# A change to a kernel

A Trainium2 kernel in Tile. Each change is traced through the code before it is run; then its result is given, and at the end why.

## The inputs

From the reference program:

~~~python
kernel_name = 'mk_gnn_resnorm_d1_gnn_r8_5393a1'
~~~

The reference program's inputs, by name, type and shape:

~~~text
x: float32 [6250, 128]
src: int32 [206250]
dst: int32 [206250]
edge_attr_32: float32 [206250, 32]
edge_attr_32_n2: float32 [206250, 32]
edge_weight: float32 [206250]
L0_gnn_rad_W1: float32 [32, 128]
L0_gnn_rad_b1: float32 [128]
L0_gnn_rad_W2: float32 [128, 128]
L0_gnn_rad_b2: float32 [128]
L0_gnn_sph_W1: float32 [32, 128]
L0_gnn_sph_b1: float32 [128]
L0_gnn_sph_W2: float32 [128, 128]
L0_gnn_sph_b2: float32 [128]
L0_gnn_Wq: float32 [128, 128]
L0_gnn_Wk: float32 [128, 128]
L0_gnn_Wv: float32 [128, 128]
~~~

## The kernel

This version passes the check below. Parts that the changes do not touch are left out, as marked.

~~~python
import math
from contextlib import ExitStack
import numpy as np
import concourse.bass as bass
import concourse.tile as tile
from concourse import mybir
from concourse.bass import ds
from concourse.masks import make_identity
from concourse._compat import with_exitstack
F32 = mybir.dt.float32
BF16 = mybir.dt.bfloat16
U8 = mybir.dt.uint8
I32 = mybir.dt.int32
AF = mybir.ActivationFunctionType
OP = mybir.AluOpType
AX = mybir.AxisListType
PSUM = bass.MemoryType.PSUM
DRAM = bass.MemoryType.DRAM
SP = mybir.EngineType.SP
ACT = mybir.EngineType.Activation
WAIT = mybir.DependencyInfo(mybir.DependencyClass.Sync, mybir.DependencyReason.DATA)
P = 128
N = 6250
D = 128
HEADS = 8
HD = D // HEADS
R = 32
E = 206250
GT = 16
QT = 4
NQ = GT // QT
NG = math.ceil(E / (P * GT))
NT = NG * GT
EG = P * GT
EQ = P * QT
QUADS = math.ceil(E / EQ)
PAIRS = math.ceil(NG / 2)
NB = math.ceil(N / P)
NBC = 7
ROWS = (NB + 1) * P
W = 32
LB = 4
ROW_BYTES = 2 * D * 4
XQ = 8
SOON = 24
MSGS = 10
ACTS = 8
RING = 16
ROW_TILES = 60
ROW_FIRST = 8
ROW_LAST = 401
ROW_LEAD = 6
ROW_ACT = 68
ROW_LOAD = 6
ROW_CARRY = 2
ROW_UNITS = {SP: 32, ACT: 32}
XU = 4
WRITE_LAG = 3
READY_LAG = 2
MAGIC = float(0x5f3759df)
ROW_SEMS = 8
CHECK = 20
XL = 3
X_FREE = 2
X_OLD = 10
FEATS_OLD = 5
NEIGHBORS = 16.0
EPS = 1e-5
SCALE = 1.0 / (math.sqrt(HD) * NEIGHBORS)
@with_exitstack
def gnn_kernel(ctx, tc, x, src, dst, weight, edges, rad_W1, rad_b1, rad_W2, rad_b2,
               sph_W1, sph_b1, sph_W2, sph_b2, Wq, Wk, Wv, out):
    nc = tc.nc
    const = ctx.enter_context(tc.tile_pool(name="const", bufs=1))
    dram = ctx.enter_context(tc.tile_pool(name="dram", bufs=1, space=DRAM))
    kv_tab = dram.tile([NB * P, 2 * D], F32, name="kv_tab")
    rel_lin = dram.tile([2, PAIRS, GT, P], BF16, name="rel_lin")
    rel_pair = dram.tile([PAIRS, NQ, NQ, 2, EQ], BF16, name="rel_pair")
    acc = dram.tile([ROWS, D], F32, name="acc")
    wkv = const.tile([P, 2 * D], F32, name="wkv")
    wq = const.tile([P, D], F32, name="wq")
    dst_i = const.tile([P, NT], I32, name="dst_i")
    src_i = const.tile([P, NT], I32, name="src_i")
    src_x = const.tile([P, math.ceil(XQ / NQ) * GT], I32, name="src_x")
    src_s = const.tile([P, SOON * QT], I32, name="src_s")
    scale = const.tile([P, NT], F32, name="scale")
    w1 = const.tile([P, D], F32, name="w1")
    w2 = const.tile([P, 2, D], F32, name="w2")
    b1 = const.tile([P, 2], F32, name="b1")
    b2 = const.tile([P, 2], F32, name="b2")
    bsum = const.tile([P, 1], F32, name="bsum")
    brow = const.tile([P, QT, D], BF16, name="brow")
    onesb = const.tile([P, P], BF16, name="onesb")
    ident = const.tile([P, P], F32, name="ident")
    col = const.tile([P, P], F32, name="col")
    row = const.tile([P, 1], F32, name="row")
    roww = const.tile([P, 1], F32, name="roww")
    ones = const.tile([P, P], F32, name="ones")
    eps = const.tile([P, 1], F32, name="eps")
    rel = const.tile([P, NT], F32, name="rel")
    gb_i = const.tile([1, NG], I32, name="gb_i")
    off = const.tile([P, NG, NQ], F32, name="off")
    rowq = const.tile([P, NG], F32, name="rowq")
    rowp = const.tile([P, NG], F32, name="rowp")
    gb = const.tile([P, NG], F32, name="gb")
    step = const.tile([P, NG - 1], F32, name="step")
    ends = const.tile([P, 8], F32, name="ends")
    general = const.tile([1, 1], I32, name="general")
    gp = ctx.enter_context(tc.tile_pool(name="group", bufs=2))
    ep = ctx.enter_context(tc.tile_pool(name="edge", bufs=2))
    acts = [ep.tile([P, EQ], F32, name=f"act_{n}", bufs=1) for n in range(ACTS)]
    aux = ctx.enter_context(tc.tile_pool(name="aux", bufs=1, space=PSUM))
    side = aux.tile([P, QT * P], F32, name="side")
    colp, rowwp = side[:, :P], side[:, P:P + 1]
    alphas = side[:, 2 * P:2 * P + QT * HEADS].rearrange("p (t h) -> p t h", h=HEADS)
    def quad_of(name, bufs, width=D):
        return ep.tile([P, QT, width], F32, name=name, bufs=bufs)
    def gather(o, table, index):
        return nc.gpsimd.indirect_dma_start(
            out=o, out_offset=None, in_=table,
            in_offset=bass.IndirectOffsetOnAxis(ap=index, axis=0))
    order = [g * NQ + j for g in range(NG) for j in (0, 2, 1, 3) if g * NQ + j < QUADS]
    row_at = [ROW_FIRST + (n + 1) * (ROW_LAST - ROW_FIRST) // ROW_TILES for n in range(ROW_TILES)]
    row_quads = {order[i] for i in row_at}
    row_of = {}
    row_done = {}
# ... lines 127 to 131 left out
    row_sems = [tc.alloc_semaphore(f"rows_{n}") for n in range(ROW_SEMS)]
    row_count = [0] * ROW_SEMS
    kv_sems = [tc.alloc_semaphore(f"kv_{n}") for n in range(RING + 1)]
    kv_count = [0] * (RING + 1)
    kv_done = {}
    def next_rows(engine, n, loads=True):
        left = rows_left[engine]
        n = min(n, owed[engine])
        while n > 0 and left and (loads or left[0][0] == 1):
            cost, issue = left.pop(0)
            issue()
            n -= cost
            owed[engine] -= cost
    r_of = {}
    feats_of, relb_of, act_of, kv_of, hot_of, hotT_of, x_of, q_of, msg_of = ({} for _ in range(9))
    po_of, part_of, to_of, tot_of, xT_of, y0_of, kq_of, pick_of, pq_of, pw_of = ({} for _ in range(10))
    def gathers(q, mark=None):
        kv = quad_of("kv", RING, 2 * D)
        at = len(kv_done) % RING
        for t in range(QT - 1 if q in row_quads else QT):
# ... lines 152 to 159 left out
            if mark is not None:
                tc.add_manual_dep(o.ins, mark.ins.name, WAIT, reason="no gather ahead of TensorE")
        kv_of[q] = kv
        kv_done[q] = kv_sems[at], kv_count[at]
    def open_tile(k, at_i):
# ... lines 165 to 167 left out
        def rows_by(engine, name, a, b):
            regs = {}
            def load(e, m):
                regs.update(zip(range(e, e + m), nc.values_load_multi_w_load_instructions(
                    at_i[q % P:q % P + 1, q // P, e:e + m], engines=(name,), min_val=0,
                    max_val=(N - 1) * ROW_BYTES,
                    skip_runtime_bounds_check_because="senders are nodes")[1]))
            def row(p):
                o = engine.dma_start(row_of[q][p:p + 1, 0, :].bitcast(U8),
                                     table[:, ds(regs.pop(p), ROW_BYTES)])
                tc.no_tile_sem_insts.add(o.ins.name)
                tc.add_to_no_dep_group(f"rows_{q}", o.ins)
                o.then_inc(row_sems[k % ROW_SEMS], 16)
                row_count[k % ROW_SEMS] += 16
                row_done[q] = row_sems[k % ROW_SEMS], row_count[k % ROW_SEMS]
                row_issued[q] = row_issued.get(q, 0) + 1
# ... lines 184 to 188 left out
            rows_left[name] += items
            return sum(cost for cost, _ in items)
        n = P - ROW_ACT
        row_open.append({SP: rows_by(nc.sync, SP, 0, n), ACT: rows_by(nc.scalar, ACT, n, P)})
    def load_rows(i, at_i):
        tiles = min(max((i - ROW_FIRST + ROW_LEAD) * ROW_TILES / (ROW_LAST - ROW_FIRST), 0), ROW_TILES)
        while len(row_open) < math.ceil(tiles):
            open_tile(len(row_open), at_i)
        for engine in owed:
            due = sum(min(max(tiles - k, 0), 1) * work[engine] for k, work in enumerate(row_open))
            owed[engine] += math.ceil(due) - row_dealt[engine]
            row_dealt[engine] = math.ceil(due)
        next_rows(SP, owed[SP])
        next_rows(ACT, owed[ACT] - (ROW_CARRY if tiles < ROW_TILES else 0))
    def kv_parts(q, t):
        if q not in row_quads:
            return [(t, kv_of[q][:, t, :])]
        return [(slice(0, QT - 1), kv_of[q][:, :QT - 1, :]), (slice(QT - 1, QT), row_of[q])]
    def pair_of(u):
        return range(2 * u, min(2 * u + 2, NG))
    def load_feats(u, mark=None):
        pair = pair_of(u)
        feats = gp.tile([P, 2, EG // 2], F32, name="feats")
        for g in pair:
            feats_of[g] = feats[:, g - pair[0], :]
        o = nc.sync.dma_start(feats[:, :len(pair), :],
                              edges[pair[0]:pair[-1] + 1].rearrange("g p e -> p g e"))
        if mark is not None:
            tc.add_manual_dep(o.ins, mark.ins.name, WAIT, reason="one signal of TensorE a quad")
    def quads_in(g):
        return min(NQ, QUADS - g * NQ)
    def load_rel(u, pool, bufs):
        pair = pair_of(u)
        n = len(pair) * EQ
        relb = pool.tile([P, 2 * EQ], BF16, name="relb", bufs=bufs)
        for g in pair:
            relb_of[g] = relb[:, (g - pair[0]) * EQ:(g - pair[0] + 1) * EQ]
        r = rel_pair[u].rearrange("j n h e -> (j n) (h e)")[:, :n]
        nc.sync.dma_start(relb[:, :n], r[:, None, :].to_broadcast([NQ * NQ, W // NQ, n]))
    made = []
    def pick(g):
        n = quads_in(g)
        pick_of[g] = gp.tile([P, NQ, W], F32, name="pick")
        nc.vector.tensor_tensor(
            pick_of[g][:, :n, :], colp[:, None, :W].to_broadcast([P, n, W]),
            off[:, g, :n, None].to_broadcast([P, n, W]), op=OP.is_equal)
    def turn_q(g, pt):
        n = quads_in(g)
        o = nc.tensor.matmul(pt[:, :n * W], x_of[g], pick_of[g][:, :n, :], start=True, stop=True)
        for m in made:
            tc.declare_no_dep(o.ins, m.ins, reason="VectorE has read it")
        xT_of[g] = gp.tile([P, P], F32, name="xT")
        return lambda: nc.scalar.activation(xT_of[g][:, :n * W], pt[:, :n * W], AF.Copy)
    def make_q(g, pt):
        n = quads_in(g) * W
        nc.tensor.matmul(pt[:n, :D], xT_of[g][:, :n], wq, start=True, stop=True)
        q_of[g] = gp.tile([P, D], F32, name="q")
        return lambda: nc.scalar.activation(q_of[g][:n, :], pt[:n, :D], AF.Copy, scale=SCALE)
    def one_hots_T(g):
        hotT_of[g] = gp.tile([P, EQ], F32, name="hotT")
        nc.vector.tensor_tensor(hotT_of[g], relb_of[g], rowwp.to_broadcast([P, EQ]),
                                op=OP.is_equal)
    def one_hots(g):
        hot_of[g] = gp.tile([P, GT, W], F32, name="hot", bufs=3)
        nc.vector.tensor_tensor(
            hot_of[g], rel[:, g * GT:(g + 1) * GT, None].to_broadcast([P, GT, W]),
            colp[:, None, :W].to_broadcast([P, GT, W]), op=OP.is_equal)
    def rows_from(table, at):
        return table.bitcast(U8).rearrange("n b -> (n b)")[ds(at, P * D * 4)].rearrange(
            "(p b) -> p b", p=P)
    def load_x(g, mark=None):
        if g not in r_of:
            n = min(XU, NG - g)
            rows = nc.values_load_multi_w_load_instructions(
                gb_i[:1, g:g + n], engines=(SP,), min_val=0, max_val=(N - P) * D * 4,
                skip_runtime_bounds_check_because="the table is clamped to it")[1]
            r_of.update(zip(range(g, g + n), rows))
        x_of[g] = gp.tile([P, D], F32, name="x", bufs=XL + 4)
        o = nc.sync.dma_start(x_of[g].bitcast(U8), rows_from(x, r_of[g]))
        if mark is not None:
            tc.add_manual_dep(o.ins, mark.ins.name, WAIT, reason="one signal of TensorE a quad")
    manual = ctx.enter_context(ExitStack())
    manual.enter_context(tc.manual_schedule())
    nc.sync.dma_start(src_x, src[:, :math.ceil(XQ / NQ) * GT])
    nc.scalar.dma_start(wkv[:, :D], Wk)
    nc.scalar.dma_start(wkv[:, D:], Wv)
    nc.scalar.dma_start(wq, Wq)
    make_identity(nc, ident)
    nc.gpsimd.iota(col, pattern=[[1, P]], base=0, channel_multiplier=0,
                   allow_small_or_imprecise_dtypes=True)
    nc.gpsimd.iota(row, pattern=[[1, 1]], base=0, channel_multiplier=1,
                   allow_small_or_imprecise_dtypes=True)
    nc.vector.memset(ones, 1.0)
    nc.vector.memset(eps, EPS)
    lit = const.tile([P, 1], F32, name="lit")
# ... lines 284 to 286 left out
    with tc.tile_pool(name="nodes", bufs=1) as nodes, \
            tc.tile_pool(name="nodes_ps", bufs=2, space=PSUM) as nps:
        chunks = [(c, min(QT, NB - c)) for c in range(0, NB, QT)]
        quads_x = order[:XQ]
        xs_of, mark_of = {}, {}
        smalls = []
# ... lines 293 to 296 left out
        def load_nodes(k):
            c, n = chunks[k]
            xs = acts[k % ACTS].rearrange("p (t d) -> p t d", d=D)
            xs_of[k] = xs
            full = min(n, N // P - c)
            if full > 0:
                nc.sync.dma_start(xs[:, :full, :],
                                  x[c * P:(c + full) * P, :].rearrange("(p n) d -> p n d", p=P))
            if full < n:
                nc.vector.memset(xs[:, full, :], 0.0)
                nc.sync.dma_start(xs[:N - (c + full) * P, full, :], x[(c + full) * P:, :])
        def gather_x(q, mark=None):
            xs_of[q, "x"] = xs = quad_of("msg", MSGS)
            for t in range(QT):
                o = gather(xs[:, t, :], x, src_x[:, q * QT + t:q * QT + t + 1])
                if mark is not None:
                    tc.add_manual_dep(o.ins, mark.ins.name, WAIT, reason="TensorE is in time")
        def turn(k, n):
            pt = nps.tile([P, QT, P], F32, name="pt", bufs=3)
            for i in range(n):
                nc.tensor.transpose(pt[:, i, :], xs_of[k][:, i, :], ident)
            xT_of[k] = nodes.tile([P, QT, P], F32, name="xT", bufs=4)
            nc.scalar.activation(xT_of[k][:, :n, :], pt[:, :n, :], AF.Copy)
        def k_and_v(k, n):
            kvs = quad_of("kv", RING, 2 * D)
            for h in range(0, n, 2):
                m = min(2, n - h)
                pk = nps.tile([P, 2, 2 * D], F32, name="pk", bufs=3)
                for i in range(m):
                    mark_of[k] = nc.tensor.matmul(pk[:, i, :], xT_of[k][:, h + i, :], wkv,
                                                  start=True, stop=True)
                nc.vector.tensor_copy(kvs[:, h:h + m, :], pk[:, :m, :])
            return kvs
        def store(k, kvs):
            c, n = chunks[k]
            nc.sync.dma_start(kv_tab[c * P:(c + n) * P, :].rearrange("(p n) d -> p n d", p=P),
                              kvs[:, :n, :])
        qbs = []
        relT = nodes.tile([P, math.ceil(NT / P), P], BF16, name="relT")
        df = rel[:1, :NG * NQ]
        b_in = nodes.tile([P, 2, D], F32, name="b_in")
        b_left = nodes.tile([P, D], F32, name="b_left")
        b_part = nodes.tile([P, D], BF16, name="b_part")
        b_all = nodes.tile([P, D], F32, name="b_all")
        b_row = nodes.tile([P, 3], F32, name="b_row")
# ... lines 342 to 356 left out
        def firsts():
            nc.vector.tensor_copy(df, dst_i[:1, ::QT])
        def starts():
            pq = nps.tile([P, NG * NQ], F32, name="pb", bufs=1)
            nc.tensor.matmul(pq, ones[:1, :], df, start=True, stop=True)
            nc.vector.tensor_scalar(pq, pq, float(N - W), 0.0, op0=OP.min, op1=OP.max)
            qbs.append(pq.rearrange("p (g j) -> p g j", j=NQ))
        def receivers(part):
            g = slice(part * NG // 4, (part + 1) * NG // 4)
            t = slice(g.start * GT, g.stop * GT)
            relv, dstv = (v[:, t].rearrange("p (g j t) -> p g j t", j=NQ, t=QT) for v in (rel, dst_i))
            nc.vector.tensor_tensor(
                relv, dstv, qbs[0][:, g, :, None].to_broadcast([P, g.stop - g.start, NQ, QT]),
                op=OP.subtract)
# ... lines 371 to 384 left out
        def steps():
            nc.vector.tensor_tensor(step, gb[:, 1:], gb[:, :NG - 1], op=OP.subtract)
            nc.vector.tensor_scalar(rowp[:, 1:], step, -1.0, row, op0=OP.mult, op1=OP.add)
            nc.vector.memset(rowp[:, :1], -1.0)
        def turn_rel(t):
            n = min(P, NT - t)
            pt = nps.tile([P, QT, P], F32, name="pt", bufs=3)
            nc.tensor.transpose(pt[:n, 0, :], rel[:, t:t + n], ident)
            nc.scalar.activation(relT[:n, t // P, :], pt[:n, 0, :], AF.Copy)
# ... lines 394 to 409 left out
        def first_rel():
            turn_rel(0)
            store_rel(0, 1)
        AHEAD = RING - 2
# ... lines 414 to 416 left out
        def first_q(f):
            q0.append(nps.tile([P, NG * NQ], F32, name="pb", bufs=1)[:, :P])
            f(0, q0[-1])()
# ... lines 420 to 422 left out
        for part in range(1, 4):
# ... lines 424 to 427 left out
        warm = nps.tile([P, NG * NQ], F32, name="pb", bufs=1)
# ... lines 429 to 472 left out
    with tc.tile_pool(name="ps", bufs=1, space=PSUM) as pp, tc.tile_pool(name="loop", bufs=1) as lp:
        turns = [pp.tile([P, EQ], F32, name=f"pq_{n}") for n in range(2)]
        def next_bank():
            turns.append(turns.pop(0))
            return turns[-1]
        def hidden_of(q, i):
            g, j = divmod(q, NQ)
            r0, c0 = 2 * R * (j // 2) + i * R, EQ * (j % 2)
            act_of[q, i] = pp.tile([P, EQ], F32, name="ph", bufs=2)
            return nc.tensor.matmul(act_of[q, i], w1[r0:r0 + R, :],
                                    feats_of[g][r0:r0 + R, c0:c0 + EQ], start=True, stop=True)
        def biases(q):
            f = (q % NQ ^ 1) * W
            pw = pp.tile([P, EQ], F32, name="pw", bufs=2)
            nc.tensor.matmul(pw, onesb[f:f + 3, :], brow[f:f + 3].rearrange("p t d -> p (t d)"),
                             start=True, stop=False)
            pw_of[q] = pw.rearrange("p (t d) -> p t d", d=D)
        def q_at_edges(q):
            g, j = divmod(q, NQ)
            b = slice(j * W, (j + 1) * W)
            pq_of[q] = next_bank().rearrange("p (t d) -> p t d", d=D)
            made.clear()
            for t in range(QT):
                if t == QT // 2:
                    biases(q)
                o = nc.tensor.matmul(pq_of[q][:, t, :], hotT_of[g][b, t * P:(t + 1) * P],
                                     q_of[g][b, :], start=True, stop=True)
                made.append(o)
            return o
        def after(o, mark, reason="one signal of TensorE a quad"):
            tc.add_manual_dep(o.ins, mark.ins.name, WAIT, reason=reason)
        def first_layers(q):
            return [hidden_of(q, i) for i in range(2)][-1]
        silu_by = []
        def silus(q, mark, between=None):
            for i in range(2):
                act = acts[len(silu_by) % ACTS]
                o = nc.scalar.activation(act, act_of[q, i], AF.Silu, bias=b1[:, i:i + 1])
                if len(silu_by) >= ACTS:
                    tc.declare_no_dep(o.ins, silu_by[-ACTS].ins, reason="TensorE has read it")
                silu_by.append(o)
                if i == 0:
                    after(o, mark)
                act_of[q, i] = act
                if i == 0 and between:
                    between()
        def weigh(q):
            pw = pw_of[q]
            for t in range(QT):
                for i in range(2):
                    o = nc.tensor.matmul(pw[:, t, :], act_of[q, i][:, t * P:(t + 1) * P], w2[:, i, :],
                                         start=False, stop=(t == QT - 1 and i == 1))
            return o
        def multiply(q, mark=None, t=slice(0, QT)):
            if t.start == 0:
                kq_of[q] = quad_of("kq", 3)
            assert q not in row_issued or row_issued[q] == P
            waits = [(f"{name}_{q}", done[q]) for name, done in (("rows", row_done), ("kv", kv_done))
                     if t.start == 0 and q in done]
            if q == order[-1] and t.stop == QT:
                waits.append(("kv_last", (kv_sems[RING], kv_count[RING])))
            for group, done in waits:
                o = nc.vector.wait_ge(*done)
                tc.declare_fence(o.ins, group=group)
            for u, kv in kv_parts(q, t):
                o = nc.vector.tensor_tensor(kq_of[q][:, u, :], pq_of[q][:, u, :], kv[:, :, :D],
                                            op=OP.mult)
                if mark is not None:
                    after(o, mark)
        def scores(q, t=slice(0, QT), weighted=True):
            n = t.stop - t.start
            m = kq_of[q][:, t, :]
            nc.vector.tensor_tensor(m, pw_of[q][:, t, :], m, op=OP.mult)
            alpha = alphas[:, t, :]
            nc.vector.tensor_reduce(alpha, m.rearrange("p t (h e) -> p t h e", e=HD), AX.X, OP.add)
            if not weighted:
                return alpha
            nc.vector.tensor_tensor(
                alpha, alpha,
                scale[:, q * QT + t.start:q * QT + t.stop, None].to_broadcast([P, n, HEADS]),
                op=OP.mult)
            return alpha
        def messages(q, alpha, t=slice(0, QT)):
            if t.start == 0:
                msg_of[q] = quad_of("msg", MSGS)
            for u, kv in kv_parts(q, t):
                n = u.stop - u.start
                nc.vector.tensor_tensor(
                    msg_of[q][:, u, :].rearrange("p t (h e) -> p t h e", e=HD),
                    kv[:, :, D:].rearrange("p t (h e) -> p t h e", e=HD),
                    alpha[:, u.start - t.start:u.stop - t.start, :, None].to_broadcast(
                        [P, n, HEADS, HD]), op=OP.mult)
        def sum_quads(g, t, j=None):
            if g not in po_of:
                po_of[g] = pp.tile([P, D], F32, name="po")
            for j in range(NQ) if j is None else (j,):
                o = nc.tensor.matmul(po_of[g][j * W:(j + 1) * W, :], hot_of[g][:, j * QT + t, :],
                                     msg_of[g * NQ + j][:, t, :], start=(t == 0), stop=(t == QT - 1))
            return o
        def wide_one_hots(q):
            t = slice(q * QT, (q + 1) * QT)
            d = gp.tile([P, QT], F32, name="d", bufs=NQ)
            nc.vector.tensor_copy(d, dst_i[:, t])
            nc.vector.tensor_scalar(d, d, gb[:, q // NQ:q // NQ + 1], None, op0=OP.subtract)
            hot_of[q, "wide"] = lp.tile([P, QT, P], F32, name="hots", bufs=3)
            nc.vector.tensor_tensor(hot_of[q, "wide"], d[:, :, None].to_broadcast([P, QT, P]),
                                    colp[:, None, :].to_broadcast([P, QT, P]), op=OP.is_equal)
        def weigh_wide(q):
            for t in range(QT):
                hot = hot_of[q, "wide"][:, t, :]
                nc.scalar.activation(hot, hot, AF.Identity, scale=scale[:, q * QT + t:q * QT + t + 1],
                                     bias=ends[:, 7:8])
        def sum_wide(q, t, start=False, stop=False):
            nc.tensor.matmul(po_of[q // NQ], hot_of[q, "wide"][:, t, :], msg_of[q][:, t, :],
                             start=start, stop=stop)
        def place(g):
            to = to_of[g] = gp.tile([P, 2, P], F32, name="to" if g < NG - 2 else f"to_{NG - g}",
                                    bufs=2 if g < NG - 2 else 1)
            if g < NG - 1:
                nc.vector.tensor_scalar(to[:, 0, :], colp, rowq[:, g:g + 1], None, op0=OP.is_equal)
            nc.vector.tensor_scalar(to[:, 1, :], colp, rowp[:, g:g + 1], None, op0=OP.is_equal)
        def part_sums(g):
            n = quads_in(g) * W
            part_of[g] = gp.tile([P, D], F32, name="part")
            nc.scalar.activation(part_of[g][:n, :], po_of[g][:n, :], AF.Copy)
        def sum_group(g, bank=None, whole=False):
            n, part, to = quads_in(g) * W, part_of[g], to_of[g]
            ph = pp.tile([P, EQ], F32, name=bank, bufs=2) if bank else next_bank()
            nc.tensor.matmul(ph[:, :D], to[:n, 0, :], part[:n, :], start=True, stop=(g == 0))
            if g:
                nc.tensor.matmul(ph[:, :D], to[:, 1, :], tot_of[g - 1], start=False, stop=True)
            tot_of[g] = gp.tile([P, D], F32, name="tot")
            copy = lambda: nc.scalar.activation(tot_of[g], ph[:, :D], AF.Copy)
            return (copy, ph) if whole else copy
        def first_of(g):
            return max(g - (g - (NG - LB)) % LB, 0)
        def y0(g):
            return y0_of[first_of(g)][0][:, g - first_of(g), :]
        def moments(g, total, added=None):
            first = first_of(g)
            if g == first:
                y0_of[g] = (lp.tile([P, LB, D], F32, name="y0", bufs=3), gp.tile([P, LB, 2], F32, name="mv"))
            y, mv = y0_of[first]
            k = g - first
            if added is None:
                nc.vector.tensor_tensor(y[:, k, :], total, x_of[g], op=OP.add)
            st = gp.tile([P, 6], F32, name="st")
            nc.vector.bn_stats(st, y[:, k, :] if added is None else added)
            nc.vector.bn_aggr(mv[:, k, :], st)
        def shifts(a, b, rs):
            first, n = first_of(a), b - a
            shift = gp.tile([P, LB], F32, name="shift")
            nc.vector.scalar_tensor_tensor(shift[:, :n], y0_of[first][1][:, a - first:b - first, 0],
                                           -1.0, rs[:, :n], op0=OP.mult, op1=OP.mult)
            return shift
        def scaled(g, rs, shift, slot, total=None):
            y = y0_of[first_of(g)][0][:, g - first_of(g), :]
            nc.scalar.activation(y, y if total is None else total, AF.Identity, scale=rs, bias=shift)
            written.append((g, y, slot))
        root_steps = []
        def inverse_roots(a, b):
            n = b - a
            v, rs, h = (gp.tile([P, LB], F32, name=name) for name in ("v", "rs", "h"))
            v, r, h = v[:, :n], rs[:, :n], h[:, :n]
            def begin(i):
                nc.vector.tensor_scalar(v, y0_of[a][1][:, :n, 1], EPS, None, op0=OP.add)
                nc.vector.tensor_scalar(r.bitcast(I32), v.bitcast(I32), -0.5, MAGIC, op0=OP.mult, op1=OP.add)
            def newton(i):
                nc.vector.tensor_tensor(h, r, r, op=OP.mult)
                nc.vector.scalar_tensor_tensor(h, h, -0.5, v, op0=OP.mult, op1=OP.mult)
                nc.vector.scalar_tensor_tensor(r, h, 1.5, r, op0=OP.add, op1=OP.mult)
            def end(i):
                newton(i)
                shift = shifts(a, b, rs)
                for g in range(a, b):
                    ready.append((g, rs[:, g - a:g - a + 1], shift[:, g - a:g - a + 1]))
                ready_at.append(min(i + READY_LAG, (NG - 1) * NQ - 2))
            root_steps.extend((begin, newton, newton, end))
        def statistics(g):
            moments(g, tot_of[g])
            if g < NG - LB and first_of(g + 1) > g:
                inverse_roots(first_of(g), g + 1)
        def write_rows(n=1, slot=None):
            for _ in range(min(n, len(written))):
                if slot is not None and slot < written[0][2] + WRITE_LAG:
                    return
                g, y, _ = written.pop(0)
                nc.sync.dma_start(rows_from(out, r_of.pop(g)), y.bitcast(U8))
        def outside(o, values, low, high):
            lo = gp.tile([values.shape[0], 2], F32, name="lo", bufs=2)
            nc.vector.tensor_reduce(lo[:, 0:1], values, AX.X, OP.min)
            nc.vector.tensor_reduce(lo[:, 1:2], values, AX.X, OP.max)
            nc.vector.tensor_scalar(lo[:, 0:1], lo[:, 0:1], float(low), None, op0=OP.is_lt)
            nc.vector.scalar_tensor_tensor(o, lo[:, 1:2], float(high), lo[:, 0:1],
                                           op0=OP.is_gt, op1=OP.add)
# ... lines 668 to 672 left out
        def verdict():
            pe = pp.tile([P, D], F32, name="po")
            nc.tensor.matmul(pe[:1, :8], ones[:, :1], ends, start=True, stop=True)
            found = gp.tile([1, 1], F32, name="found")
            nc.vector.tensor_reduce(found, pe[:1, :8], AX.X, OP.add)
            nc.vector.tensor_scalar(general, found, 0.0, None, op0=OP.is_gt)
        rows_f = quad_of("kq", 3).rearrange("p t d -> p (t d)")[:, :QUADS]
        at_i = lp.tile([P, math.ceil(QUADS / P), P], I32, name="at_i")
        def turn_rows():
            pt = next_bank().rearrange("p (t d) -> p t d", d=P)
            full = QUADS // P
            for i in range(full + 1):
                n = min(P, QUADS - i * P)
                nc.tensor.transpose(pt[:n, i, :], rows_f[:, i * P:i * P + n], ident)
            nc.vector.tensor_copy(at_i[:, :full, :], pt[:, :full, :])
            nc.vector.tensor_copy(at_i[:n, full, :], pt[:n, full, :])
        written, ready, ready_at = [], [], []
        load_rel(1, lp, 2)
        silus(order[0], first_layers(order[0]))
        pick(1)
        q_at_edges(order[0])
        mark = first_layers(order[1])
        silus(order[1], mark)
        gathers(order[AHEAD - 1], mark)
        nc.scalar.activation(rows_f, src_i[:, QT - 1:QUADS * QT:QT], AF.Copy, scale=float(ROW_BYTES))
        multiply(order[0])
        mark = weigh(order[0])
        seen = [mark] * X_OLD
        for g in range(NG - 1):
            for slot, j in enumerate((0, 2, 1, 3)):
                q = g * NQ + j
                i = g * NQ + slot
                turned, past, last = None, seen[-X_OLD], seen[-1]
                if slot == 0 and g == CHECK + len(checks) + 1:
                    verdict()
                if slot == 0:
                    turned = turn_q(g + 1, next_bank())
                if slot == 1 and 2 <= g:
                    turned = sum_group(g - 2)
                if slot == 2:
                    turned = make_q(g + 1, next_bank())
                if 1 <= g:
                    for t in ((), (0, 1), (2,), (3,))[slot]:
                        mark = sum_quads(g - 1, t)
                first_layers(order[i + 2])
                mark = q_at_edges(order[i + 1])
                seen.append(mark)
                weigh(order[i + 1])
                def copies():
                    next_rows(ACT, 1, loads=False)
                    if turned:
                        turned()
                    if 1 <= g and slot == 3:
                        part_sums(g - 1)
                    next_rows(ACT, 1, loads=False)
                silus(order[i + 2], mark, copies)
                if ready and ready_at[-1] <= i:
                    scaled(*ready.pop(0), i)
                if i + AHEAD < len(order):
                    gathers(order[i + AHEAD], last)
                multiply(order[i + 1], mark)
                messages(q, scores(q))
                if slot == 0:
                    if g + XL < NG:
                        load_x(g + XL, past)
                if slot == 1 and g % 2 == 0 and 2 <= g and g + 2 < NG:
                    load_feats((g + 2) // 2, seen[-FEATS_OLD])
                if slot == 2 and g % 2 == 1 and g + 3 < NG:
                    load_rel((g + 3) // 2, lp, 2)
                if slot == 0 and 1 <= g:
                    one_hots(g)
                if slot == 1:
                    one_hots_T(g + 1)
                    if g + 2 < NG:
                        pick(g + 2)
                if slot == (2 if g < NG - 2 else 0) and 1 <= g:
                    place(g - 1)
                if slot == 1:
                    write_rows(1, i)
                for _ in range(min(len(root_steps), 1 if g < NG - 2 else 2)):
                    root_steps.pop(0)(i)
                if slot == (3 if g < NG - 2 else 2):
                    if 2 <= g:
                        statistics(g - 2)
                if slot == 3:
                    if CHECK <= g < CHECK + len(checks):
                        checks[g - CHECK]()
                if g == NG - 4 and slot == 0:
                    place(NG - 2)
                if g == NG - 4 and slot == 1:
                    wide_one_hots(order[-1])
                if g == NG - 4 and slot == 3:
                    place(NG - 1)
                if g == NG - 3 and slot in (0, 2):
                    wide_one_hots(order[slot // 2 - 3])
                if g == NG - 2 and slot == 0:
                    n = nc.values_load(general, min_val=0, max_val=1)
                if g == NG - 3 and slot in (1, 3):
                    weigh_wide(order[slot // 2 - 3])
                if g == NG - 2 and slot == 1:
                    weigh_wide(order[-1])
                if i == 0:
                    turn_rows()
                load_rows(i, at_i)
        g, (a, b, c) = NG - 1, order[-3:]
        first_layers(c)
        mark = q_at_edges(b)
        weigh(b)
        silus(c, mark)
        while ready:
            scaled(*ready.pop(0), 0)
        sd = gp.tile([P, LB], F32, name="sd")
        rs = gp.tile([P, LB], F32, name="rs")
        def roots(a, b):
            i, j = a - (NG - LB), b - (NG - LB)
            nc.scalar.activation(sd[:, i:j], y0_of[NG - LB][1][:, i:j, 1], AF.Sqrt, bias=eps)
        def inverses(a, b):
            i, j = a - (NG - LB), b - (NG - LB)
            nc.vector.reciprocal(rs[:, i:j], sd[:, i:j])
        def normalized(g, engine, total):
            i, y = g - (NG - LB), y0(g)
            engine.tensor_scalar(y, total, y0_of[NG - LB][1][:, i, 0:1], rs[:, i:i + 1],
                                 op0=OP.subtract, op1=OP.mult)
            return y
        def sum_added(g, bank):
            ph = bank[:, D:2 * D]
            nc.tensor.matmul(ph, ident, x_of[g], start=True, stop=False)
            nc.tensor.matmul(ph, to_of[g][:, 0, :], part_of[g], start=False, stop=False)
            nc.tensor.matmul(ph, to_of[g][:, 1, :], tot_of[g - 1], start=False, stop=True)
            return ph
        def scaled_and_sent(g, total):
            i = g - (NG - LB)
            inverses(g, g + 1)
            shift = shifts(g, g + 1, rs[:, i:i + 1])
            scaled(g, rs[:, i:i + 1], shift[:, 0:1], 0, total)
            write_rows(1)
        first, second = slice(0, QT - 1), slice(QT - 1, QT)
        roots(g - 3, g - 2)
        write_rows(len(written))
        messages(a, scores(a, weighted=False))
        multiply(b, mark)
        mark = q_at_edges(c)
        turned, bank = sum_group(g - 2, "ph", True)
        y2 = sum_added(g - 2, bank)
        for t in range(QT):
            sum_quads(g - 1, t)
        turned()
        part_sums(g - 1)
        scaled_and_sent(g - 3, None)
        weigh(c)
        turned, bank = sum_group(g - 1, "ph", True)
        y1 = sum_added(g - 1, bank)
        messages(b, scores(b, weighted=False))
        po_of[g] = pp.tile([P, D], F32, name="po")
        nc.tensor.matmul(po_of[g], ident, x_of[g], start=True, stop=False)
        for q in (a, b):
            for t in range(QT):
                sum_wide(q, t)
        moments(g - 2, None, added=y2)
        roots(g - 2, g - 1)
        turned()
        nc.tensor.matmul(po_of[g], to_of[g][:, 1, :], tot_of[g - 1], start=False, stop=False)
        multiply(c, mark, first)
        scaled_and_sent(g - 2, y2)
        alpha = scores(c, first, weighted=False)
        moments(g - 1, None, added=y1)
        roots(g - 1, g)
        messages(c, alpha, first)
        for t in range(QT - 1):
            sum_wide(c, t)
        multiply(c, None, second)
        scaled_and_sent(g - 1, y1)
        messages(c, scores(c, second, weighted=False), second)
        sum_wide(c, QT - 1, stop=True)
        moments(g, None, added=po_of[g])
        roots(g, g + 1)
        inverses(g, g + 1)
        normalized(g, nc.vector, po_of[g])
        nc.sync.dma_start(out[N - P:, :], y0(g))
        assert not written and not ready
    manual.close()
    def scatter_add(index, values):
        nc.gpsimd.indirect_dma_start(out=acc, out_offset=bass.IndirectOffsetOnAxis(ap=index, axis=0),
                                     in_=values, in_offset=None, compute_op=OP.add)
    def general_group(g):
        with tc.tile_pool(name="lg", bufs=1) as lg, tc.tile_pool(name="lb", bufs=1) as lb, \
                tc.tile_pool(name="lps", bufs=1, space=PSUM) as pp:
            feats = lg.tile([P, EG // 2], F32, name="feats_l")
            nc.sync.dma_start(feats, edges[ds(g, 1)].rearrange("o p e -> (o p) e"))
            cols = ds(g * GT, GT)
            src_g = lg.tile([P, GT], I32, name="src_g")
            nc.vector.tensor_copy(src_g, src_i[:, cols])
            dst_g = lg.tile([P, GT], I32, name="dst_g")
            nc.vector.tensor_copy(dst_g, dst_i[:, cols])
            dstf_g = lg.tile([P, GT], F32, name="dstf_g")
            nc.vector.tensor_copy(dstf_g, dst_g)
            scale_g = lg.tile([P, GT], F32, name="scale_g")
            nc.vector.tensor_copy(scale_g, scale[:, cols])
            for j in range(NQ):
                kv = lb.tile([P, QT, 2 * D], F32, name="kv_l")
                qe = lb.tile([P, QT, D], F32, name="qe_l")
                xe = lb.tile([P, QT, D], F32, name="xe_l")
# ... lines 875 to 877 left out
                px = pp.tile([P, QT, P], F32, name="px_l")
                for t in range(QT):
                    nc.tensor.transpose(px[:, t, :], xe[:, t, :], ident)
                nc.vector.tensor_copy(xe, px)
                pq = pp.tile([P, QT, D], F32, name="pq_l")
                for t in range(QT):
                    nc.tensor.matmul(pq[:, t, :], xe[:, t, :], wq, start=True, stop=True)
                nc.vector.tensor_scalar(qe, pq, SCALE, None, op0=OP.mult)
                r0, c0 = 2 * R * (j // 2), EQ * (j % 2)
                act = lb.tile([P, 2, EQ], F32, name="act_l")
                for i in range(2):
                    ph = pp.tile([P, EQ], F32, name="ph_l")
                    r = slice(r0 + i * R, r0 + (i + 1) * R)
                    nc.tensor.matmul(ph, w1[r, :], feats[r, c0:c0 + EQ], start=True, stop=True)
                    nc.scalar.activation(act[:, i, :], ph, AF.Silu, bias=b1[:, i:i + 1])
                pt = pp.tile([P, EQ], F32, name="pt_l")
                for i in range(2):
                    nc.tensor.matmul(pt, w2[:, i, :], act[:, i, :], start=(i == 0), stop=(i == 1))
                wt = act[:, 0, :]
                nc.vector.tensor_scalar(wt, pt, bsum, None, op0=OP.add)
                pw = pp.tile([P, QT, D], F32, name="pw_l")
                for t in range(QT):
                    nc.tensor.transpose(pw[:, t, :], wt[:, t * P:(t + 1) * P], ident)
                m = qe
                nc.vector.tensor_tensor(m, qe, kv[:, :, :D], op=OP.mult)
                nc.vector.tensor_tensor(m, m, pw, op=OP.mult)
                alpha = lb.tile([P, QT, HEADS], F32, name="alpha_l")
                nc.vector.tensor_reduce(alpha, m.rearrange("p t (h e) -> p t h e", e=HD), AX.X, OP.add)
                nc.vector.tensor_tensor(
                    alpha, alpha,
                    scale_g[:, j * QT:(j + 1) * QT, None].to_broadcast([P, QT, HEADS]), op=OP.mult)
                msg = xe
                nc.vector.tensor_tensor(
                    msg.rearrange("p t (h e) -> p t h e", e=HD),
                    kv[:, :, D:].rearrange("p t (h e) -> p t h e", e=HD),
                    alpha[:, :, :, None].to_broadcast([P, QT, HEADS, HD]), op=OP.mult)
                for t in range(QT):
                    d = dstf_g[:, j * QT + t:j * QT + t + 1]
                    pd = pp.tile([P, P], F32, name="pd")
                    nc.tensor.transpose(pd, d.to_broadcast([P, P]), ident)
                    same = lb.tile([P, P], F32, name="same")
                    nc.vector.tensor_scalar(same, pd, d, None, op0=OP.is_equal)
                    earlier = lb.tile([P, P], F32, name="earlier")
                    nc.vector.tensor_tensor(earlier, same, before, op=OP.mult)
                    to = lb.tile([P, 4], F32, name="to")
                    nc.vector.tensor_reduce(to[:, 0:1], earlier, AX.X, OP.max)
                    nc.vector.tensor_tensor(to[:, 1:2], spare, d, op=OP.subtract)
                    nc.vector.tensor_tensor(to[:, 2:3], to[:, 1:2], to[:, 0:1], op=OP.mult)
                    to_i = lb.tile([P, 1], I32, name="to_i")
                    nc.vector.tensor_tensor(to_i, to[:, 2:3], d, op=OP.add)
                    ps = pp.tile([P, D], F32, name="ps_l")
                    nc.tensor.matmul(ps, same, msg[:, t, :], start=True, stop=True)
                    part = lb.tile([P, D], F32, name="part_l")
                    nc.scalar.activation(part, ps, AF.Copy)
                    scatter_add(to_i, part)
    def general_rows(r):
        with tc.tile_pool(name="ln", bufs=1) as lp:
            a = lp.tile([P, D], F32, name="a")
            nc.sync.dma_start(a, acc[ds(r, P), :])
            st = lp.tile([P, 6], F32, name="st_l")
            nc.vector.bn_stats(st, a)
            mv = lp.tile([P, 2], F32, name="mv_l")
            nc.vector.bn_aggr(mv, st)
            sd = lp.tile([P, 1], F32, name="sd_l")
            nc.scalar.activation(sd, mv[:, 1:2], AF.Sqrt, bias=eps)
            rs = lp.tile([P, 1], F32, name="rs_l")
            nc.vector.reciprocal(rs, sd)
            y = lp.tile([P, D], F32, name="y_l")
# ... lines 946 to 949 left out
    with held.Else():
        before = const.tile([P, P], F32, name="before")
        nc.vector.tensor_scalar(before, col, row, None, op0=OP.is_lt)
        spare = const.tile([P, 1], F32, name="spare")
# ... lines 954 to 960 left out
_WEIGHTS = ["rad_W1", "rad_b1", "rad_W2", "rad_b2", "sph_W1", "sph_b1", "sph_W2", "sph_b2",
            "Wq", "Wk", "Wv"]
def _columns(v, mode):
    return np.pad(np.asarray(v), (0, NT * P - E), mode=mode).reshape(NT, P).T
def _features(*both):
    halves = [np.pad(np.asarray(v), ((0, NT * P - E), (0, 0))).reshape(NG, 2, EG // 2, R)
              for v in both]
    return np.stack(halves, axis=2).transpose(0, 1, 2, 4, 3).reshape(NG, P, EG // 2)
def kernel(**inputs):
# ... lines 970 to 981 left out
    for name, v in given.items():
        v = np.ascontiguousarray(v)
        arrays[f"in_{name}"] = v
        args.append(nc.dram_tensor(f"in_{name}", v.shape, mybir.dt.from_np(v.dtype),
                                   kind="ExternalInput").ap())
    out = nc.dram_tensor("out_0", (N, D), F32, kind="ExternalOutput").ap()
# ... lines 988 to 991 left out
~~~

## The check

Each version is built for the chip and then run in the instruction-level simulator with its race detector on. The run must end, and the outputs must be finite and agree with the reference within bounds. A version can fail by a data race, a semaphore race, a deadlock, NaN or inf, wrong values, a read of memory that it has not written, or a refusal by the build. The simulator fills memory that was never written with NaN and refuses most reads of bytes that still belong to an earlier tile. Tile gives a tile its slot at its first write; tiles of one tag take their slots in the order in which the code first writes them, while other ready work may be reordered; a deadlock over slots is found when the kernel is built.

## Change 1, to the kernel above

~~~diff
--- before.py
+++ after.py
@@ -60,6 +60,7 @@
 MAGIC = float(0x5f3759df)
 ROW_SEMS = 8
 CHECK = 20
+ENDS = 9
 XL = 3
 X_FREE = 2
 X_OLD = 10
@@ -248,8 +249,8 @@
         hotT_of[g] = gp.tile([P, EQ], F32, name="hotT")
         nc.vector.tensor_tensor(hotT_of[g], relb_of[g], rowwp.to_broadcast([P, EQ]),
                                 op=OP.is_equal)
-    def one_hots(g):
-        hot_of[g] = gp.tile([P, GT, W], F32, name="hot", bufs=3)
+    def one_hots(g, pool=None):
+        hot_of[g] = (pool or gp).tile([P, GT, W], F32, name="hot", bufs=1 if pool else 3)
         nc.vector.tensor_tensor(
             hot_of[g], rel[:, g * GT:(g + 1) * GT, None].to_broadcast([P, GT, W]),
             colp[:, None, :W].to_broadcast([P, GT, W]), op=OP.is_equal)
@@ -574,7 +575,7 @@
             d = gp.tile([P, QT], F32, name="d", bufs=NQ)
             nc.vector.tensor_copy(d, dst_i[:, t])
             nc.vector.tensor_scalar(d, d, gb[:, q // NQ:q // NQ + 1], None, op0=OP.subtract)
-            hot_of[q, "wide"] = lp.tile([P, QT, P], F32, name="hots", bufs=3)
+            hot_of[q, "wide"] = lp.tile([P, QT, P], F32, name="hots")
             nc.vector.tensor_tensor(hot_of[q, "wide"], d[:, :, None].to_broadcast([P, QT, P]),
                                     colp[:, None, :].to_broadcast([P, QT, P]), op=OP.is_equal)
         def weigh_wide(q):
@@ -582,14 +583,12 @@
                 hot = hot_of[q, "wide"][:, t, :]
                 nc.scalar.activation(hot, hot, AF.Identity, scale=scale[:, q * QT + t:q * QT + t + 1],
                                      bias=ends[:, 7:8])
-        def sum_wide(q, t, start=False, stop=False):
-            nc.tensor.matmul(po_of[q // NQ], hot_of[q, "wide"][:, t, :], msg_of[q][:, t, :],
-                             start=start, stop=stop)
+        def sum_wide(q, o, t, stop=False):
+            nc.tensor.matmul(o, hot_of[q, "wide"][:, t, :], msg_of[q][:, t, :], start=False, stop=stop)
         def place(g):
             to = to_of[g] = gp.tile([P, 2, P], F32, name="to" if g < NG - 2 else f"to_{NG - g}",
                                     bufs=2 if g < NG - 2 else 1)
-            if g < NG - 1:
-                nc.vector.tensor_scalar(to[:, 0, :], colp, rowq[:, g:g + 1], None, op0=OP.is_equal)
+            nc.vector.tensor_scalar(to[:, 0, :], colp, rowq[:, g:g + 1], None, op0=OP.is_equal)
             nc.vector.tensor_scalar(to[:, 1, :], colp, rowp[:, g:g + 1], None, op0=OP.is_equal)
         def part_sums(g):
             n = quads_in(g) * W
@@ -757,20 +756,18 @@
                 if slot == 3:
                     if CHECK <= g < CHECK + len(checks):
                         checks[g - CHECK]()
-                if g == NG - 4 and slot == 0:
+                if g == NG - ENDS and slot == 0:
+                    n = nc.values_load(general, min_val=0, max_val=1)
+                if g == NG - ENDS + 1 and slot == 0:
                     place(NG - 2)
-                if g == NG - 4 and slot == 1:
+                if g == NG - ENDS + 1 and slot == 1:
                     wide_one_hots(order[-1])
-                if g == NG - 4 and slot == 3:
+                if g == NG - ENDS + 2 and slot == 0:
                     place(NG - 1)
-                if g == NG - 3 and slot in (0, 2):
-                    wide_one_hots(order[slot // 2 - 3])
-                if g == NG - 2 and slot == 0:
-                    n = nc.values_load(general, min_val=0, max_val=1)
-                if g == NG - 3 and slot in (1, 3):
-                    weigh_wide(order[slot // 2 - 3])
-                if g == NG - 2 and slot == 1:
+                if g == NG - ENDS + 2 and slot == 1:
                     weigh_wide(order[-1])
+                if g == NG - ENDS + 2 and slot == 3:
+                    one_hots(NG - 1, lp)
                 if i == 0:
                     turn_rows()
                 load_rows(i, at_i)
@@ -794,60 +791,58 @@
             engine.tensor_scalar(y, total, y0_of[NG - LB][1][:, i, 0:1], rs[:, i:i + 1],
                                  op0=OP.subtract, op1=OP.mult)
             return y
-        def sum_added(g, bank):
-            ph = bank[:, D:2 * D]
-            nc.tensor.matmul(ph, ident, x_of[g], start=True, stop=False)
-            nc.tensor.matmul(ph, to_of[g][:, 0, :], part_of[g], start=False, stop=False)
-            nc.tensor.matmul(ph, to_of[g][:, 1, :], tot_of[g - 1], start=False, stop=True)
-            return ph
-        def scaled_and_sent(g, total):
+        def scaled_and_sent(g):
             i = g - (NG - LB)
             inverses(g, g + 1)
             shift = shifts(g, g + 1, rs[:, i:i + 1])
-            scaled(g, rs[:, i:i + 1], shift[:, 0:1], 0, total)
+            scaled(g, rs[:, i:i + 1], shift[:, 0:1], 0)
             write_rows(1)
         first, second = slice(0, QT - 1), slice(QT - 1, QT)
         roots(g - 3, g - 2)
         write_rows(len(written))
-        messages(a, scores(a, weighted=False))
+        messages(a, scores(a))
         multiply(b, mark)
         mark = q_at_edges(c)
-        turned, bank = sum_group(g - 2, "ph", True)
-        y2 = sum_added(g - 2, bank)
+        weigh(c)
+        turned, total2 = sum_group(g - 2, "ph", True)
         for t in range(QT):
             sum_quads(g - 1, t)
+        end = next_bank()[:, :D]
+        nc.tensor.matmul(end, ident, x_of[g], start=True, stop=False)
         turned()
         part_sums(g - 1)
-        scaled_and_sent(g - 3, None)
-        weigh(c)
-        turned, bank = sum_group(g - 1, "ph", True)
-        y1 = sum_added(g - 1, bank)
-        messages(b, scores(b, weighted=False))
-        po_of[g] = pp.tile([P, D], F32, name="po")
-        nc.tensor.matmul(po_of[g], ident, x_of[g], start=True, stop=False)
+        scaled_and_sent(g - 3)
+        messages(b, scores(b))
+        turned, total1 = sum_group(g - 1, "ph", True)
+        at = [slice(q % NQ * W, (q % NQ + 1) * W) for q in (a, b)]
         for q in (a, b):
             for t in range(QT):
-                sum_wide(q, t)
-        moments(g - 2, None, added=y2)
+                sum_quads(g, t, q % NQ)
+        multiply(c, mark, first)
+        turned()
+        alpha = scores(c, first, weighted=False)
+        part_of[g] = gp.tile([P, D], F32, name="part")
+        for r in at:
+            nc.scalar.activation(part_of[g][r, :], po_of[g][r, :], AF.Copy)
+        messages(c, alpha, first)
+        moments(g - 2, total2[:, :D])
         roots(g - 2, g - 1)
-        turned()
-        nc.tensor.matmul(po_of[g], to_of[g][:, 1, :], tot_of[g - 1], start=False, stop=False)
-        multiply(c, mark, first)
-        scaled_and_sent(g - 2, y2)
-        alpha = scores(c, first, weighted=False)
-        moments(g - 1, None, added=y1)
+        nc.tensor.matmul(end, to_of[g][:, 1, :], tot_of[g - 1], start=False, stop=False)
+        for r in at:
+            nc.tensor.matmul(end, to_of[g][r, 0, :], part_of[g][r, :], start=False, stop=False)
+        for t in range(QT - 1):
+            sum_wide(c, end, t)
+        multiply(c, None, second)
+        scaled_and_sent(g - 2)
+        messages(c, scores(c, second, weighted=False), second)
+        sum_wide(c, end, QT - 1, stop=True)
+        moments(g - 1, total1[:, :D])
         roots(g - 1, g)
-        messages(c, alpha, first)
-        for t in range(QT - 1):
-            sum_wide(c, t)
-        multiply(c, None, second)
-        scaled_and_sent(g - 1, y1)
-        messages(c, scores(c, second, weighted=False), second)
-        sum_wide(c, QT - 1, stop=True)
-        moments(g, None, added=po_of[g])
+        moments(g, None, added=end)
         roots(g, g + 1)
+        scaled_and_sent(g - 1)
         inverses(g, g + 1)
-        normalized(g, nc.vector, po_of[g])
+        normalized(g, nc.vector, end)
         nc.sync.dma_start(out[N - P:, :], y0(g))
         assert not written and not ready
     manual.close()
~~~

### Trace

1. The hunks in order.
- `ENDS = 9`: a new constant.
- `one_hots(g, pool=None)`: with a pool, "hot" comes from that pool at `bufs=1`.
- `wide_one_hots`: "hots" in `lp` loses `bufs=3` and takes the pool's 1.
- `sum_wide`: the output becomes an argument; `start=False` always.
- `place`: `to[:, 0, :]` is written for NG-1 too.
- Loop schedule: `values_load`, `place`, `wide_one_hots`, `weigh_wide` move earlier, and the wide calls remain only for `order[-1]`; `one_hots(NG - 1, lp)` is new.
- Tail: `sum_added` goes; `end = next_bank()[:, :D]` accumulates; quads a, b go through `sum_quads`, `part_of[g]` and `to_of[g][r, 0, :]`; `moments` adds `x_of` on VectorE; `weigh(c)` moves up.

2. Numbers. NG = ceil(206250/2048) = 101, QUADS = ceil(206250/512) = 403. Group 100 holds 400, 402, 401 in `order`, so a=400, b=402, c=401. `len(order)` = 403, and the loop's last `order[i + 1]`, at i=399, is 400. `at` = [0:32, 64:96]. `NG - ENDS` = 92: load at 92, `place(99)` and `wide_one_hots(401)` at 93, `place(100)`, `weigh_wide(401)`, `one_hots(100, lp)` at 94.

3. Slots. Does a one-slot tag get two live tiles? "hots" is allocated once, for 401. `lp` "hot" is allocated once. `to_2` and `to_1` are single. "hots" shrinks by 4 KiB per partition and "hot" adds 16·32·4 = 2 KiB, so SBUF use falls. `verdict()` writes `general` at g = 21 + len(checks). `tables` and `checks` are left out. `checks[g - CHECK]` reduces through `ends` of 8 columns, which suggests a trip well before 92, though the printed lines do not fix it.

4. "po" has one slot. `sum_quads(99, t)` allocates `po_of[99]`, and `part_sums(99)` is its last reader. `sum_quads(100, 0, 0)` then allocates `po_of[100]`. `part_sums(99)` needs only `turned()` before it on ScalarE, so the slot frees. For a, `start=(t == 0)` opens quadrant 0. For b it opens quadrant 2. The Trainium skill, "PSUM — Partial Sum Buffer", states that groups in different quadrants of a bank are independent. The copies read exactly 0:32 and 64:96, both written.

5. "part" has two slots. 98 is read by `sum_group(98)`, 99 by `sum_group(99)`, and 100 takes the slot of 98 after that read. The matmuls read `part_of[g][r, :]` only, so unwritten rows 32:64 and 96:128 are untouched. "tot": 97 is last read by `sum_group(98)` and by `statistics(97)` in the loop; 98 takes the slot of 96, and 99 takes the slot of 97. `moments` reads `total2` and `total1` from PSUM and needs no "tot". "ph" has two slots: `first_layers(c)` fills both and `silus(c)` frees them. `total2` and `total1` then take one each, with no third allocation before `moments`. No slot cycle arises.

6. Banks of `turns`. `q_at_edges(b)` takes X, `q_at_edges(c)` takes Y, and `sum_group(…, "ph")` takes neither. `end` therefore takes X. `multiply(b, mark)` has read X before the identity matmul in program order, and Tile tracks that write after read. `pq_of[c]` stays in Y for both `multiply(c, …)` calls. No later `next_bank()` occurs, so the only `start=True` on X is the identity matmul over 128 partitions, and all later adds find their bits set.

7. `weigh(c)` earlier. "pw" has two slots: a, b, then c in `biases(c)`, after `scores(a)` has read a's. `silus(c, mark)` precedes it. The accumulation onto the bias matmul keeps its form.

8. Values. `scores(a)` and `scores(b)` now weight by `scale`, and `hot_of[100]` is unweighted, as in the loop. c stays `weighted=False` with `weigh_wide(401)` scaling its one-hot. `end` = x + carry of `tot_of[99]` + parts of a, b + wide c. `moments(98, total2)` writes y = total + `x_of[98]`, and `scaled` with no total reads y. `rowq[:, 100]` is newly read by `place`. Its writer in `tables` is left out; the tile is `[P, NG]`. `weigh_wide` reads `ends[:, 7:8]` at g=94, after the checks.

9. Statistics order. `first_of(98..100)` = 97, so `mv` and `y0` come from `moments(97)` in the loop. `roots(98, 99)` follows `moments(98)`; `scaled_and_sent(98)` follows it. `roots(99, 100)` precedes `scaled_and_sent(99)`. `written` empties after each `write_rows(1)`. `r_of[98]` and `r_of[99]` are still unpopped.

10. The new matmuls into `end`:
`for r in at: nc.tensor.matmul(end, to_of[g][r, 0, :], part_of[g][r, :], start=False, stop=False)`
The first has both operands on partitions 0:32, K=32, M=128, N=128. The second has both on partitions 64:96. The Trainium skill, "TensorE: Matmul & The Clock Gate", states that the row tile comes from the operands' start partition and that matmuls sliced to distinct row groups run concurrently, starting a few ns apart. These two are row tiles 0 and 2 of one tiling mode, adjacent on TensorE. Both write X[:, :128] on all four quadrants.

11. Does anything separate them? The Trainium skill, "PSUM — Partial Sum Buffer", states that different row tiles cannot access one bank at once, that software must synchronise them, and that such writes raised the collision error at four or more columns. Tile gives two TensorE instructions queue order only, which does not cover row tiles. The first matmul waits for the ScalarE copy of rows 0:32 and for `tot_of[99]` through its predecessor. The second waits for the copy of rows 64:96, the next ScalarE instruction. Neither waits on the other's completion: the copy of rows 64:96 depends on `sum_quads`, which lie before the first matmul. No `after(...)` or `add_manual_dep` stands between them. The pair is unordered.

12. Comparison with the unchanged code. `q_at_edges` writes one bank from row tile j·32 alone. `biases(q)` uses `(q % NQ ^ 1) * W`, another row tile, and writes the separate "pw" bank. `hidden_of` gives each row tile its own "ph" tile. The passing version thus keeps concurrent row tiles in different banks, and the old tail reached `po_of[g]` only with K=128 matmuls. The new pair is the first with two 32-row tiles back to back in one bank.

13. Weighing. Slots, banks, accumulation flags and reads of written bytes close in steps 3 to 9. `rowq[:, 100]` rests on unprinted lines and carries no finding. The fault the printed lines show is the pair in steps 10 and 11: two writes from different row tiles into the same bank and quadrants with no wait between them, unordered on every schedule. The forecast is a PSUM bank conflict reported as a data race at the second `at` matmul; a refusal at build for the same pair ranks second.

Verdict before the run: it fails with a data race (chance of passing: 22 in 100).

### Result

The version failed with a data race.

~~~text
PsumBankConflict: PSUM bank conflict (core 0): PE WRITE(pq_0_831) and the earlier PE WRITE(pq_0_831) both use PSUM bank 1, partitions 0-31, and nothing orders them: the earlier instruction is PE instruction #8653 and engine PE is only synchronized with PE instructions through #8651. PSUM collision: two Tensor Engine matmuls from different row tiles (stationary operands at SBUF partitions 0 and 64, tiling mode 32x128) write the same PSUM bank quadrant (partitions 0-127 and 0-127) without ordering. The PE array runs different row tiles of one tiling mode concurrently; on trn2 this is NRT error 1004 (PSUM_COLLISION) at 4 or more fp32 columns per matmul and silently wrong sums at 1-2 columns.
Prior Instruction I-46122 :  PE Matmult wait:S[Activation_49]>=1348 out=[dt.float32@pq_0_831_set:[[512, 128], [1, 128]]] in=[dt.float32@part_46111_set:[[128, 32], [1, 128]], dt.float32@to_1_43701_set:[[256, 32], [1, 128]]] start_tensor_calc=False stop_tensor_calc=False tile_size=(32, 128) tile_position=(0, 0) 
Current Instruction I-46123 :  PE Matmult wait:S[Activation_49]>=1349 out=[dt.float32@pq_0_831_set:[[512, 128], [1, 128]]] in=[dt.float32@part_46111_set+8192:[[128, 32], [1, 128]], dt.float32@to_1_43701_set+16384:[[256, 32], [1, 128]]] start_tensor_calc=False stop_tensor_calc=False tile_size=(32, 128) tile_position=(64, 0) 
~~~

## Trying a fix

Step 11 found this fault. Instructions #8653 and #8651 in the message belong to the two `to_of[g][r, 0, :]` matmuls of step 10: row tiles (0, 0) and (64, 0), mode 32x128, both writing `pq_0_831`, which is `end`. One full-height matmul over zero-filled gap rows removes the second row tile; a wait would only separate them.

~~~diff
--- before.py
+++ after.py
@@ -823,4 +823,5 @@
         alpha = scores(c, first, weighted=False)
         part_of[g] = gp.tile([P, D], F32, name="part")
+        nc.vector.memset(part_of[g], 0.0)
         for r in at:
             nc.scalar.activation(part_of[g][r, :], po_of[g][r, :], AF.Copy)
@@ -829,6 +830,5 @@
         roots(g - 2, g - 1)
         nc.tensor.matmul(end, to_of[g][:, 1, :], tot_of[g - 1], start=False, stop=False)
-        for r in at:
-            nc.tensor.matmul(end, to_of[g][r, 0, :], part_of[g][r, :], start=False, stop=False)
+        nc.tensor.matmul(end, to_of[g][:, 0, :], part_of[g], start=False, stop=False)
         for t in range(QT - 1):
             sum_wide(c, end, t)
~~~

Every matmul into `end` now spans 128 rows, so no pair of row tiles is left in that bank. Rows 32:64 and 96:128 of `part_of[g]` are zero and those of `to_of[g]` are comparison results, so they add nothing. The memset becomes the first write of the slot of part 98, whose reader precedes it, so no cycle arises. What remains is a later fault or wrong values through `rowq[:, 100]`, whose writer is left out; a pass is likely. Chance of passing: 86 in 100.

The patched version passed the check.

The pass confirms that no unordered pair of row tiles reaches `end` and that the zero-filled rows leave the outputs within bounds; the patched version was not run on a chip. It cures the fault by making one matmul of the two; both copies now also wait for the memset. The cause misreads #8651: the message says PE was "only synchronized with PE instructions through #8651", so that number names neither matmul of the pair.

## Why change 1 failed

The deciding rule is in the message and on the PSUM page of the Trainium skill cited in step 11: different row tiles must not access one bank at once, and software must order them. Before the change, the tail's matmuls into `po_of[g]` all used 128 rows, so no such pair arose. On a chip, overlap of this pair would give error 1004 at 4 or more columns; this kernel was not run there.

The trace in hindsight. The forecast of a data race was right. Steps 10 and 11 decided it and hold, as the message shows. The build did not refuse the pair, so the second-ranked outcome of step 13 fell away.

Step 3 (the trip of `verdict()`) and step 8 (`rowq[:, 100]`, `ends[:, 7:8]`) rested on left-out lines. The patched version keeps those reads and passed, which settles them in the simulator only.

To carry over. When a change adds matmuls whose operands are slices of fewer than 128 partitions that start in different row tiles, check each output bank. Two row tiles of one tiling mode writing the same bank quadrant need different banks or quadrants, a wait on the first's completion or an explicit drain between them, or a single row tile, such as one merged matmul over rows that are all written.
